# Attention output-projection bias moved from a PE accumulation step to GpSimd adds on the residual, with its load, semaphores and set-up code

A Trainium2 kernel in raw Bass, reviewed for correctness before it was run.

## The reference

~~~python
import numpy as np
import jax
import jax.numpy as jnp
def _softmax(x, axis=-1):
    return jax.nn.softmax(x, axis=axis)
def _gelu(x):
    return jax.nn.gelu(x, approximate=True)
def _silu(x):
    return jax.nn.silu(x)
def _sigmoid(x):
    return jax.nn.sigmoid(x)
def _layernorm(x, axis=-1, eps=1e-05):
    m = jnp.mean(x, axis=axis, keepdims=True)
    v = jnp.var(x, axis=axis, keepdims=True)
    return (x - m) / jnp.sqrt(v + eps)
def _scatter_add(tgt, idx, src, axis=0):
    return tgt.at[idx].add(src)
def _segment_sum(src, seg, n):
    return jax.ops.segment_sum(src, seg, n)
kernel_name = 'mk_macaron_d1_jaxref_r4_fb561a'
def setup_inputs(seed: int=0):
    np.random.seed(seed)
    _w = jnp.asarray
    def _L0_attn_setup():
        import jax, jax.numpy as jnp
        import numpy as np
        HEADS = 16
        key = jax.random.key(seed)
        k1, k2, k3 = jax.random.split(key, 3)
        B, N, C = (4, 1024, 256)
        x = jax.random.normal(k1, (B, N, C), dtype=jnp.float32)
        w_qkv = jax.random.normal(k2, (3 * C, C), dtype=jnp.float32) * C ** (-0.5)
        w_proj = jax.random.normal(k3, (C, C), dtype=jnp.float32) * C ** (-0.5)
        b_proj = jnp.zeros((C,), dtype=jnp.float32)
        return {'x': x, 'w_qkv': w_qkv, 'w_proj': w_proj, 'b_proj': b_proj}
    _L0_attn_in = _L0_attn_setup()
    def _L0_ffn_setup():
        import jax, jax.numpy as jnp
        import numpy as np
        DIM = 256
        E = 16
        TOPK = 2
        G = 4
        TOPK_G = 2
        INTER = 128
        N_SHARED = 2
        ROUTE_SCALE = 1.0
        def _gate(xf, gate_w, gate_b):
            scores = xf @ gate_w.T
            scores = jax.nn.softmax(scores.astype(jnp.float32), axis=-1)
            orig = scores
            scores = scores + gate_b
            T = xf.shape[0]
            sg = scores.reshape(T, G, E // G)
            group_scores = jax.lax.top_k(sg, 2)[0].sum(-1)
            _, gidx = jax.lax.top_k(group_scores, TOPK_G)
            keep = jax.nn.one_hot(gidx, G).sum(axis=1) > 0
            sg = jnp.where(keep[:, :, None], sg, -jnp.inf)
            scores = sg.reshape(T, E)
            _, idx = jax.lax.top_k(scores, TOPK)
            weights = jnp.take_along_axis(orig, idx, axis=1)
            weights = (weights * ROUTE_SCALE).astype(xf.dtype)
            return (weights, idx)
        key = jax.random.key(seed)
        ks = jax.random.split(key, 16)
        s = lambda fan_in: 1.0 / np.sqrt(fan_in)
        inp = {'x': jax.random.normal(ks[0], (4, 256, DIM), dtype=jnp.float32), 'gate_w': jax.random.normal(ks[1], (E, DIM), dtype=jnp.float32) * s(DIM), 'gate_b': jnp.zeros((E,), dtype=jnp.float32), 'We1': jax.random.normal(ks[2], (E, DIM, INTER), dtype=jnp.float32) * s(DIM), 'be1': jnp.zeros((E, INTER), dtype=jnp.float32), 'We2': jax.random.normal(ks[3], (E, INTER, DIM), dtype=jnp.float32) * s(INTER), 'be2': jnp.zeros((E, DIM), dtype=jnp.float32), 'We3': jax.random.normal(ks[4], (E, DIM, INTER), dtype=jnp.float32) * s(DIM), 'be3': jnp.zeros((E, INTER), dtype=jnp.float32), 'ws1': jax.random.normal(ks[5], (DIM, N_SHARED * INTER), dtype=jnp.float32) * s(DIM), 'bs1': jnp.zeros((N_SHARED * INTER,), dtype=jnp.float32), 'ws2': jax.random.normal(ks[6], (N_SHARED * INTER, DIM), dtype=jnp.float32) * s(N_SHARED * INTER), 'bs2': jnp.zeros((DIM,), dtype=jnp.float32), 'ws3': jax.random.normal(ks[7], (DIM, N_SHARED * INTER), dtype=jnp.float32) * s(DIM), 'bs3': jnp.zeros((N_SHARED * INTER,), dtype=jnp.float32)}
        return inp
    _L0_ffn_in = _L0_ffn_setup()
    _d = {'L0_attn_x': _L0_attn_in['x'], 'L0_attn_w_qkv': _L0_attn_in['w_qkv'], 'L0_attn_w_proj': _L0_attn_in['w_proj'], 'L0_attn_b_proj': _L0_attn_in['b_proj'], 'L0_ffn_gate_w': _L0_ffn_in['gate_w'], 'L0_ffn_gate_b': _L0_ffn_in['gate_b'], 'L0_ffn_We1': _L0_ffn_in['We1'], 'L0_ffn_be1': _L0_ffn_in['be1'], 'L0_ffn_We2': _L0_ffn_in['We2'], 'L0_ffn_be2': _L0_ffn_in['be2'], 'L0_ffn_We3': _L0_ffn_in['We3'], 'L0_ffn_be3': _L0_ffn_in['be3'], 'L0_ffn_ws1': _L0_ffn_in['ws1'], 'L0_ffn_bs1': _L0_ffn_in['bs1'], 'L0_ffn_ws2': _L0_ffn_in['ws2'], 'L0_ffn_bs2': _L0_ffn_in['bs2'], 'L0_ffn_ws3': _L0_ffn_in['ws3'], 'L0_ffn_bs3': _L0_ffn_in['bs3']}
    _x0 = _d['L0_attn_x']
    _d['L0_attn_x'] = jax.random.normal(jax.random.fold_in(jax.random.key(seed), 1), (8, 1024, 256), dtype=_x0.dtype)
    del _x0
    return _d
def reference(L0_attn_x, L0_attn_w_qkv, L0_attn_w_proj, L0_attn_b_proj, L0_ffn_gate_w, L0_ffn_gate_b, L0_ffn_We1, L0_ffn_be1, L0_ffn_We2, L0_ffn_be2, L0_ffn_We3, L0_ffn_be3, L0_ffn_ws1, L0_ffn_bs1, L0_ffn_ws2, L0_ffn_bs2, L0_ffn_ws3, L0_ffn_bs3):
    def _L0_attn_ref(x, w_qkv, w_proj, b_proj):
        import jax, jax.numpy as jnp
        import numpy as np
        HEADS = 16
        B, N, C = x.shape
        H = HEADS
        D = C // H
        qkv = x @ w_qkv.T
        q, k, v = jnp.split(qkv, 3, axis=-1)
        def to_bhdn(t):
            return t.reshape(B, N, H, D).transpose(0, 2, 3, 1)
        q = jax.nn.relu(to_bhdn(q))
        k = jax.nn.relu(to_bhdn(k))
        v = to_bhdn(v)
        eps = jnp.finfo(q.dtype).eps
        ksum = k.sum(axis=-1)
        z = 1.0 / (jnp.einsum('bhd,bhdn->bhn', ksum, q) + eps)
        context = jnp.einsum('bhdn,bhen->bhde', v, k)
        out = jnp.einsum('bhde,bhen->bhdn', context, q)
        out = out * z[:, :, None, :]
        out = out.transpose(0, 3, 1, 2).reshape(B, N, C)
        return out @ w_proj.T + b_proj
    def _L0_ffn_ref(x, gate_w, gate_b, We1, be1, We2, be2, We3, be3, ws1, bs1, ws2, bs2, ws3, bs3):
        import jax, jax.numpy as jnp
        import numpy as np
        DIM = 256
        E = 16
        TOPK = 2
        G = 4
        TOPK_G = 2
        INTER = 128
        N_SHARED = 2
        ROUTE_SCALE = 1.0
        def _gate(xf, gate_w, gate_b):
            scores = xf @ gate_w.T
            scores = jax.nn.softmax(scores.astype(jnp.float32), axis=-1)
            orig = scores
            scores = scores + gate_b
            T = xf.shape[0]
            sg = scores.reshape(T, G, E // G)
            group_scores = jax.lax.top_k(sg, 2)[0].sum(-1)
            _, gidx = jax.lax.top_k(group_scores, TOPK_G)
            keep = jax.nn.one_hot(gidx, G).sum(axis=1) > 0
            sg = jnp.where(keep[:, :, None], sg, -jnp.inf)
            scores = sg.reshape(T, E)
            _, idx = jax.lax.top_k(scores, TOPK)
            weights = jnp.take_along_axis(orig, idx, axis=1)
            weights = (weights * ROUTE_SCALE).astype(xf.dtype)
            return (weights, idx)
        shape = x.shape
        xf = x.reshape(-1, DIM)
        weights, idx = _gate(xf, gate_w, gate_b)
        combine = (jax.nn.one_hot(idx, E, dtype=xf.dtype) * weights[..., None]).sum(1)
        h1 = jnp.einsum('td,edi->tei', xf, We1) + be1
        h3 = jnp.einsum('td,edi->tei', xf, We3) + be3
        h = jax.nn.silu(h1) * h3
        yo = jnp.einsum('tei,eid->ted', h, We2) + be2
        y = jnp.einsum('te,ted->td', combine, yo)
        z = jax.nn.silu(xf @ ws1 + bs1) * (xf @ ws3 + bs3) @ ws2 + bs2
        return (y + z).reshape(shape)
    x = L0_attn_x
    x = x + 0.5 * _L0_ffn_ref(_layernorm(x, axis=-1), L0_ffn_gate_w, L0_ffn_gate_b, L0_ffn_We1, L0_ffn_be1, L0_ffn_We2, L0_ffn_be2, L0_ffn_We3, L0_ffn_be3, L0_ffn_ws1, L0_ffn_bs1, L0_ffn_ws2, L0_ffn_bs2, L0_ffn_ws3, L0_ffn_bs3)
    x = x + _L0_attn_ref(_layernorm(x, axis=-1), L0_attn_w_qkv, L0_attn_w_proj, L0_attn_b_proj)
    x = x + 0.5 * _L0_ffn_ref(_layernorm(x, axis=-1), L0_ffn_gate_w, L0_ffn_gate_b, L0_ffn_We1, L0_ffn_be1, L0_ffn_We2, L0_ffn_be2, L0_ffn_We3, L0_ffn_be3, L0_ffn_ws1, L0_ffn_bs1, L0_ffn_ws2, L0_ffn_bs2, L0_ffn_ws3, L0_ffn_bs3)
    return x
_drawn_inputs = setup_inputs
def setup_inputs(seed=0):
    import zlib
    import numpy as np
    out = dict(_drawn_inputs(seed))
    spreads = {'L0_attn_b_proj': (0.0, 0.1),
     'L0_ffn_gate_b': (0.0, 0.1),
     'L0_ffn_be1': (0.0, 0.556),
     'L0_ffn_be2': (0.0, 0.343),
     'L0_ffn_be3': (0.0, 0.547),
     'L0_ffn_bs1': (0.0, 0.1),
     'L0_ffn_bs2': (0.0, 0.1),
     'L0_ffn_bs3': (0.0, 0.1)}
    factors = {}
    for name, (base, spread) in spreads.items():
        noise = np.random.default_rng([zlib.crc32(name.encode()), seed]).standard_normal(out[name].shape)
        drawn = base * np.exp(spread * noise) if base else spread * noise
        out[name] = jnp.asarray(drawn.astype(out[name].dtype))
    for name, factor in factors.items():
        out[name] = (out[name] * factor).astype(out[name].dtype)
    return out
~~~

## The kernel before

This version passed the check below.

Parts that the change does not touch are left out, as marked.

~~~python
from contextlib import ExitStack
import numpy as np
import concourse.bass as bass
from concourse import mybir
FP32, BF16 = mybir.dt.float32, mybir.dt.bfloat16
I32, U32 = mybir.dt.int32, mybir.dt.uint32
ALU, ACT, AX = mybir.AluOpType, mybir.ActivationFunctionType, mybir.AxisListType
P = 128
BATCHES, SEQ, C = 8, 1024, 256
TOKENS = BATCHES * SEQ
NT = SEQ // P
KC = C // P
E, GROUPS, INTER = 16, 4, 128
PER_GROUP = E // GROUPS
SHARED = 2 * INTER
HALF = SEQ // 2
HEADS, HD = 16, 16
CH = P // HD
LN_EPS = 1e-5
EPS = float(np.finfo(np.float32).eps)
ROW = C + 3
REGION = TOKENS + P
TILES = 2 * TOKENS // P + E - 1
SPARE = E * REGION
SPARE_TILES = TILES - 2 * TOKENS // P
XG_ROWS = SPARE + SPARE_TILES * P
TQ = P * 2
BE2, BS2 = 0, E * C
BPROJ = BS2 + C
NBIAS = BPROJ + C
SLOTS = 8
YSLOTS = 3
RB = 3
XS = 3
EARLY = 3
PIECES = 2
FSLOTS = 6
PIECE = NT * C // PIECES
LAYERS = 2
PAIRS = NT // 2
# ... lines 41 to 58 left out
def allocate(nc, ctx):
    m = Names()
    def sb(name, shape, dt=FP32):
        return ctx.enter_context(nc.sbuf_tensor(name, shape, dt))
    m.xres = sb("xres", [P, BATCHES, NT, C])
    m.w13 = sb("w13", [P, E * KC * 2 * INTER])
    m.w2 = sb("w2", [P, E * C])
    m.b13 = sb("b13", [P, 2 * INTER])
    m.tile_b13 = sb("tile_b13", [P, 2, TILES])
    m.bias_rows = sb("bias_rows", [P, C], BF16)
    m.be2 = sb("be2", [P, E * C])
    m.gate_w = sb("gate_w", [P, KC, E])
    m.gate_b = sb("gate_b", [P, E])
    m.ws1 = sb("ws1", [P, KC, SHARED])
    m.ws3 = sb("ws3", [P, KC, SHARED])
    m.ws2 = sb("ws2", [P, KC, C])
    m.bs1 = sb("bs1", [P, KC])
    m.bs3 = sb("bs3", [P, KC])
    m.w_att = sb("w_att", [P, KC * 4 * C])
    m.w_qkv = m.w_att[:, 0:KC * 3 * C].rearrange("p (c n) -> p c n", c=KC)
    m.w_proj = m.w_att[:, KC * 3 * C:].rearrange("p (c n) -> p c n", c=KC)
    m.ident = sb("ident", [P, P])
    m.ones3 = sb("ones3", [P, P], BF16)
    m.ones_b = sb("ones_b", [P, P], BF16)
    m.before = sb("before", [P, P], BF16)
    m.rev = sb("rev", [P, E])
    m.earlier = sb("earlier", [P, GROUPS, GROUPS])
    m.region0 = sb("region0", [P, E])
    m.rev_part = sb("rev_part", [P, 1])
    m.tile_no = sb("tile_no", [P, 2])
    m.head_mask = sb("head_mask", [P, P])
    m.minus_half = sb("minus_half", [P, NT])
# ... lines 91 to 128 left out
    m.slot_f = sb("slot_f", [P, 2, NT])
    m.slots = sb("slots", [P, XS, 2, NT], U32)
    m.sel = sb("sel", [P, NT + 1, E], BF16)
    m.carry = sb("carry", [P, E])
# ... lines 133 to 159 left out
    m.bank = [ctx.enter_context(nc.psum_tensor(f"bank{i}", [P, 512], FP32)) for i in range(8)]
# ... lines 161 to 171 left out
    m.xnTs = [part.rearrange("p (c n) -> p c n", c=KC)
              for part in (m.xn[:, :, :].rearrange("p i c -> p (i c)"), m.xnT[:, :, :].rearrange("p c n -> p (c n)"),
                           m.w_att[:, :], m.w2[:, 0:KC * SEQ], m.w2[:, KC * SEQ:2 * KC * SEQ],
                           m.w13[:, 2 * NT * ROW:2 * NT * ROW + KC * SEQ], m.w13[:, NT * ROW:NT * ROW + KC * SEQ],
# ... lines 176 to 184 left out
    m.rsilu = m.att[:, RB * KC * C:RB * (KC * C + P)].rearrange("p (n w) -> p n w", n=RB)
    m.ry = m.xn
    m.table = m.att[0:1, NT * ROW:NT * ROW + 2 * TQ].bitcast(I32)
    m.gT = m.work.rearrange("p (g m n) -> p g m n", g=2, m=2)
    m.silu = sb("silu", [P, 2, HALF])
    m.kq = m.work.rearrange("p (i n) -> p i n", i=NT)
    m.ylq = m.rows[:, 0:YSLOTS * 4 * C].rearrange("p (s k n) -> p s k n", s=YSLOTS, k=2)
    m.m_sb = m.rows[:, YSLOTS * 4 * C:YSLOTS * 4 * C + KC * C].rearrange("p (c n) -> p c n", c=KC)
    m.ksum_part = m.rows[:, YSLOTS * 4 * C + KC * C:YSLOTS * 4 * C + 2 * KC * C].rearrange("p (h n) -> p h n", h=2)
    return m
PARTS = 6 * BATCHES + 1
LEAD = (0, EARLY)
FIRST = ((0, 5, 9, 14, 18, 23, 27, 32, 37), (0, 5, 9, 14, 18, 23))
HELD = ((44, 46, 48), (35, *range(37, PARTS)))
TAIL = tuple(tuple(n for n in range(FIRST[L][-1], PARTS) if n not in HELD[L]) for L in range(LAYERS))
UPS, DOWNS = (4 * 7 + 2, 4 * 14), (PAIRS * 7 + 2, PAIRS * 14)
HELD_UP, HELD_DOWN = ((7, 2), (14, 0)), ((7, 1), (14, 0))
BIASED = (7, 6, 0, 1, 2, 3, 4, 5)
# ... lines 203 to 225 left out
        return 0, "up", 0
    b, k = divmod(n - 1, 6)
    return ((b, "up", 1), (b, "up", 2), (b, "down", 0), (b, "up", 3), (b + 1, "up", 0), (b, "down", 1))[k]
def slot_uses(L, n):
    return len(range(n, TILES * (L + 1), SLOTS))
def program(nc, m, d, sem):
    s = Names()
    s.passed = sem("waits_passed")
    s.pool_steps, s.dve_steps = sem("pool_steps"), sem("dve_steps")
    s.bias_loaded, s.bias_split, s.bias_bounced = sem("bias_loaded"), sem("bias_split"), sem("bias_bounced")
    s.rows_zeroed, s.bias_placed = sem("rows_zeroed"), sem("bias_placed")
    s.x_first, s.first_stats, s.first_rstd, s.first_nmr = (
        sem(f"first_half_{name}") for name in ("in", "stats", "rstd", "nmr"))
    s.x_in = [sem(f"x_in{b}") for b in range(BATCHES)]
    s.weights_in, s.experts_in, s.att_weights_in = sem("ffn_weights_in"), sem("experts_in"), sem("att_weights_in")
    s.spare_out, s.setup_done = sem("spare_out"), sem("setup_done")
    s.stats_ready, s.rstd_ready, s.nmr_ready = sem("stats_ready"), sem("rstd_ready"), sem("nmr_ready")
    s.xn_half, s.xT_ready, s.xT_copied = sem("xn_half"), sem("xT_ready"), sem("xT_copied")
    s.logits_ready, s.shift_ready, s.exp_ready = sem("logits_ready"), sem("shift_ready"), sem("exp_ready")
    s.sel_ready, s.rank_ready, s.rank_read = sem("sel_ready"), sem("rank_ready"), sem("rank_read")
# ... lines 246 to 258 left out
    s.combined, s.a_stats_ready, s.a_rstd_ready = sem("combined"), sem("a_stats_ready"), sem("a_rstd_ready")
    s.a_nmr_ready, s.a_xn_half = sem("a_nmr_ready"), sem("a_xn_half")
    s.a_xT_ready, s.a_xT_copied = sem("a_xT_ready"), sem("a_xT_copied")
    s.k_ready, s.k_copied, s.g_ready, s.g_copied = sem("k_ready"), sem("k_copied"), sem("g_ready"), sem("g_copied")
# ... lines 263 to 267 left out
    s.ay_ready, s.ay_added = sem("ay_ready"), sem("ay_added")
    s.routed_in = [sem(f"routed_in{n}") for n in range(YSLOTS)]
    s.f_loaded = [sem(f"f_loaded{n}") for n in range(FSLOTS)]
    s.f_added, s.f_stored = sem("f_added"), sem("f_stored")
    s.weighted, s.f_weighted = sem("weighted"), sem("f_weighted")
    ffn_loads = ((m.gate_w[:], d.gate_w), (m.gate_b[:], d.gate_b), (m.ws1[:], d.ws1), (m.ws3[:], d.ws3),
                 (m.ws2[:], d.ws2), (m.bs1[:], d.bs1), (m.bs3[:], d.bs3))
    expert_loads = ((m.w13[:], d.w13), (m.w2[:], d.w2), (m.b13[0:E, :], d.be13))
    att_loads = ((m.w_qkv, d.w_qkv), (m.w_proj, d.w_proj))
    nb = NBIAS // P
    bias_f, bias_r = m.xn[:, 0, 0:nb], m.xn[:, 1, 0:nb]
    bias_p = m.xn[:, 2, :].bitcast(BF16)[:, 0:3 * nb].rearrange("p (k n) -> p k n", k=3)
    xT_ps, logits_ps, y_ps, h1_ps, h3_ps = m.bank[0], m.bank[1], m.bank[2:4], m.bank[4:6], m.bank[6:8]
    logits = logits_ps[:, 0:NT * E].rearrange("p (i e) -> p i e", e=E)
    ranks_at = [bank[:, 0:(NT + 1) * E] for bank in (xT_ps, logits_ps)]
    rT_ps, ry_ps, rh_ps = m.bank[0:2], (m.bank[2], m.bank[3], m.bank[7]), m.bank[4:4 + RB]
    axT_ps, k_ps, g_ps, q_ps, ctx_ps = m.bank[0:2], m.bank[2:4], m.bank[4], m.bank[5:7], m.bank[7]
    ay_ps = (ctx_ps, g_ps)
    gram_ps = (g_ps, ctx_ps)
    def x_tiles(b, i, n):
        return m.xres[:, b, i:i + n, :].rearrange("p i c -> p (i c)")
    def piece(n):
        b, h = divmod(n, PIECES)
# ... lines 291 to 299 left out
    with nc.Block() as block:
        @block.sync
        def _(sp):
            xv = d.x.rearrange("b (p j) c -> b p (j c)", p=P)
            def load_x(b):
                sp.dma_start(m.xres[:, b, :, :].rearrange("p j c -> p (j c)"), xv[b]).then_inc(s.x_in[b], 16)
            def pads(L):
                sp.wait_ge(s.pads_ready, L + 1)
# ... lines 308 to 312 left out
            def load_rows(L):
# ... lines 314 to 317 left out
                for i in range(TILES):
                    t = L * TILES + i
                    if i == SLOTS:
                        sp.wait_ge(s.y_ready, DOWNS[L])
                        sp.dma_start(m.be2[:, 0:E * C // 2], be2[0:E * C // 2].rearrange("(o c) -> o c", o=1)
                                     .to_broadcast([P, E * C // 2])).then_inc(s.be2_in, 16)
                    wait(sp, s.rT_ready, t + 1 - SLOTS)
                    wait(sp, s.rmeta_ready, t + 1 - SLOTS)
                    apart(sp, s.passed)
                    row = sp.value_load(m.table[0:1, TQ + i:TQ + i + 1], min_val=0, max_val=XG_ROWS - P)
                    sp.dma_start(m.rin[:, t % SLOTS, :], d.xg[bass.ds(row, P), :]).then_inc(s.rows_in[t % SLOTS], 16)
            def all_routed(L):
                for n in range(SLOTS):
                    sp.wait_ge(s.rows_out[n], 16 * slot_uses(L, n))
            be2 = d.biases[BE2:BE2 + E * C]
            yv = d.yt.rearrange("(k b p j) c -> b p k (j c)", k=2, b=BATCHES, p=P)
            sp.dma_start(m.half_bs2[:], d.biases[BS2:BS2 + C].rearrange("(o c) -> o c", o=1).to_broadcast([P, C])
                         ).then_inc(s.bs2_in, 16)
            sp.dma_start(bias_f, d.biases.rearrange("(p f) -> p f", p=P)).then_inc(s.bias_loaded, 16)
            sp.wait_ge(s.x_first, 16)
            load_x(1)
            sp.wait_ge(s.bias_split, 3)
            sp.dma_start(d.bias_parts.rearrange("k (p f) -> p k f", p=P), bias_p).then_inc(s.bias_bounced, 16)
            load_x(2)
            sp.wait_ge(s.bias_bounced, 16)
            sp.wait_ge(s.rows_zeroed, 1)
            sp.dma_start(m.bias_rows[0:3, :], d.bias_parts[:, BPROJ:BPROJ + C]).then_inc(s.bias_placed, 16)
            for b in range(3, BATCHES):
                load_x(b)
            for dst, src in expert_loads:
                sp.dma_start(dst, src).then_inc(s.experts_in, 16)
            sp.dma_start(m.be2[:, E * C // 2:], be2[E * C // 2:].rearrange("(o c) -> o c", o=1)
                         .to_broadcast([P, E * C // 2])).then_inc(s.be2_in, 16)
            sp.wait_ge(s.setup_done, 1)
            for i in range(SPARE_TILES):
                sp.dma_start(d.xg[SPARE + i * P:SPARE + (i + 1) * P, :], m.pad[:]).then_inc(s.spare_out, 16)
            pads(0)
# ... lines 355 to 383 left out
            sp.wait_ge(s.f_stored, 16 * BATCHES * PIECES)
        @block.tensor
        def _(pe):
            def transpose(r, n):
# ... lines 388 to 396 left out
                for j in range(4):
                    last = nc.tensor.transpose(xT_ps[:, j * P:(j + 1) * P],
                                               m.xs[buffer_of(r)][:, 4 * g + j, c * P:(c + 1) * P], m.ident[:])
                last.then_inc(s.xT_ready, 1)
            def gate(r, i):
# ... lines 402 to 407 left out
                for c in range(KC):
                    last = nc.tensor.matmul(logits_ps[:, i * E:(i + 1) * E], xnT[:, c, i * P:(i + 1) * P],
                                            m.gate_w[:, c, :], start=c == 0, stop=c == KC - 1)
                if i == NT - 1:
# ... lines 412 to 532 left out
            def experts(L):
# ... lines 534 to 538 left out
                for i in range(-2, TILES + 2):
# ... lines 540 to 559 left out
                    if routed(i - 2):
# ... lines 561 to 564 left out
                        nc.tensor.matmul(ry_ps[y % RB][:, 0:C], m.rgT[:, y % RB, :],
                                         m.w2[:, bass.ds(e, C)], start=True, stop=True).then_inc(s.ry_ready, 1)
            def a_transpose(b, n):
                g, c = divmod(n, KC)
                pe.wait_ge(s.a_xn_half, 2 * b + g + 1)
                wait(pe, s.a_xT_copied, 4 * b + n - (b == 0))
                if b == 0 and n == 0:
# ... lines 572 to 587 left out
            def gram(b, i):
# ... lines 589 to 593 left out
                for c in range(KC):
                    last = nc.tensor.matmul(gram_ps[c][:, 0:C], m.xn[:, i, c * P:(c + 1) * P], m.kq[:, i, :],
                                            start=i == 0, stop=i == NT - 1)
                if i == NT - 1:
                    last.then_inc(s.g_ready, 1)
            def queries(b, p):
# ... lines 600 to 603 left out
                for t in range(2):
                    i = 2 * p + t
                    for c in range(KC):
                        last = nc.tensor.matmul(q_ps[p % 2][:, t * C:(t + 1) * C], m.xnT[:, c, i * P:(i + 1) * P],
                                                m.w_qkv[:, c, 0:C], start=c == 0, stop=c == KC - 1)
                last.then_inc(s.q_ready, 1)
            def spread_ksum(b):
                pe.wait_ge(s.ksum_ready, 2 * b + 2)
                pe.wait_ge(s.g_copied, 2 * b + 2)
                for h in range(2):
                    last = nc.tensor.matmul(ctx_ps[:, 0:C], m.ones_f[:], m.ksum_part[:, h, :],
                                            start=h == 0, stop=h == 1)
                last.then_inc(s.ksum_spread, 1)
            def context(b):
                pe.wait_ge(s.ksum_copied, b + 1)
                for c in range(KC):
                    for q in range(KC):
                        last = nc.tensor.matmul(ctx_ps[:, C + c * P:C + (c + 1) * P],
                                                m.w_qkv[:, q, 2 * C + c * P:2 * C + (c + 1) * P],
                                                m.g_sb[:, q, c * P:(c + 1) * P], start=q == 0, stop=q == KC - 1)
                last.then_inc(s.ctx_ready, 1)
            def mixer(b):
                pe.wait_ge(s.ctx_masked, b + 1)
                for c in range(KC):
                    last = nc.tensor.matmul(g_ps[:, c * C:(c + 1) * C], m.ctx_sb[:, c, :], m.w_proj[:, c, :],
                                            start=True, stop=True)
                last.then_inc(s.mixer_ready, 1)
            def transpose_q(b, p):
# ... lines 632 to 636 left out
                for t in range(2):
                    for c in range(KC):
                        n = t * KC + c
                        last = nc.tensor.transpose(q_ps[p % 2][:, n * P:(n + 1) * P],
                                                   m.kq[:, 2 * p + t, c * P:(c + 1) * P], m.ident[:])
                last.then_inc(s.qT_ready, 1)
            def outputs(b, p):
                pe.wait_ge(s.qT_copied, PAIRS * b + p + 1)
                pe.wait_ge(s.mixer_copied, b + 1)
                if p >= 2:
                    pe.wait_ge(s.ay_added, PAIRS * b + p - 1)
                for t in range(2):
                    out = ay_ps[p % 2][:, t * C:(t + 1) * C]
                    for c in range(KC):
                        n = t * KC + c
                        nc.tensor.matmul(out, m.qT_sb[:, p % 2, n * P:(n + 1) * P], m.m_sb[:, c, :],
                                         start=c == 0, stop=False)
                    last = nc.tensor.matmul(out, m.ones3[:], m.bias_rows[:], start=False, stop=True)
                last.then_inc(s.ay_ready, 1)
            pe.wait_ge(s.setup_done, 1)
            for n in range(4):
                transpose(0, n)
            pe.wait_ge(s.weights_in, 16 * len(ffn_loads))
            route(0)
            experts(0)
            for n in HELD[0]:
                shared(0, n)
            pe.wait_ge(s.att_weights_in, 16 * len(att_loads))
            pe.wait_ge(s.bias_placed, 16)
            for n in range(4):
                a_transpose(0, n)
            keys(0, 0)
            keys(0, 1)
            for b in range(BATCHES):
                more = b + 1 < BATCHES
                fresh, ranked = early_in(b, 0), early_in(b, 1)
                def early_transpose(n):
                    if fresh is not None:
# ... lines 675 to 715 left out
        def _(act):
            def normalise(r, tiles=range(NT)):
# ... lines 718 to 725 left out
                for i in tiles:
                    last = nc.scalar.activation(m.xs[buffer_of(r)][:, i, 0:C], m.xres[:, b, i, :], ACT.Identity,
                                                bias=own.nmr[:, i:i + 1], scale=own.rstd[:, i:i + 1])
                    if i % PAIRS == PAIRS - 1:
                        last.then_inc(s.xn_half, 1)
            def copy_xT(r, n):
                g, c = divmod(n, KC)
                act.wait_ge(s.xT_ready, 4 * r + n + 1)
                if XS <= r < BATCHES:
                    act.wait_ge(s.h3_ready, 4 * (r - XS) + 4)
                elif r == 0:
                    act.wait_ge(s.bias_bounced, 16)
                elif r == BATCHES + EARLY:
                    act.wait_ge(s.scattered[XS + 1], rows_sent(BATCHES + 1))
                elif r == BATCHES + EARLY + 1:
                    act.wait_ge(s.scattered[XS], rows_sent(BATCHES + 2))
                if r > BATCHES + EARLY:
                    act.wait_ge(s.ay_ready, BATCHES * PAIRS)
                nc.scalar.copy(m.xnTs[xnT_of(r)][:, c, g * HALF:(g + 1) * HALF], xT_ps[:]).then_inc(s.xT_copied, 1)
            def shared(L, n):
                b, kind, u = part_of(n)
                if b == BATCHES or kind == "down":
                    return
                mi = u % 2
# ... lines 750 to 837 left out
            def a_normalise(b, tiles):
                act.wait_ge(s.a_nmr_ready, b + 1)
                wait(act, s.g_ready, b)
                for i in tiles:
                    last = nc.scalar.activation(m.xn[:, i, :], m.xres[:, b, i, :], ACT.Identity,
                                                bias=m.nmr[:, i:i + 1], scale=m.rstd[:, i:i + 1])
                    if i % PAIRS == PAIRS - 1:
                        last.then_inc(s.a_xn_half, 1)
            def a_copy_xT(b, n):
                g, c = divmod(n, KC)
# ... lines 848 to 864 left out
            def copy_qT(b, p):
                act.wait_ge(s.qT_ready, PAIRS * b + p + 1)
                wait(act, s.ay_ready, PAIRS * b + p - 1)
                nc.scalar.copy(m.qT_sb[:, p % 2, :], q_ps[p % 2][:]).then_inc(s.qT_copied, 1)
            x0_in = d.x.rearrange("b (p j) c -> b p (j c)", p=P)[0]
            for h in range(2):
# ... lines 871 to 893 left out
            for b in range(BATCHES):
# ... lines 895 to 923 left out
                act.wait_ge(s.mixer_ready, b + 1)
                nc.scalar.copy(m.m_sb.rearrange("p c n -> p (c n)"), g_ps[:]).then_inc(s.mixer_copied, 1)
                for p in range(PAIRS):
                    copy_qT(b, p)
# ... lines 928 to 942 left out
        def _(dve):
            TT, TR = nc.vector.tensor_tensor, nc.vector.tensor_reduce
            ch = Chain(dve, s.dve_steps)
            def per_tile(ap):
                return ap.rearrange("p (i o) -> p i o", o=1).to_broadcast([P, NT, E])
            def per_expert(ap):
                return ap[:].rearrange("p (o e) -> p o e", o=1).to_broadcast([P, NT, E])
            def stats(b, tiles, own=m.own):
# ... lines 951 to 1021 left out
            def choices(r):
                dve.wait_ge(s.logits_ready, r + 1)
                ch.then(TR(m.mx[:], logits, AX.X, ALU.max))
                TT(m.sh[:], logits, per_tile(m.mx[:]), ALU.subtract).then_inc(s.shift_ready, 1)
                yield
                dve.wait_ge(s.exp_ready, r + 1)
# ... lines 1028 to 1231 left out
            def a_negate_mean(b):
                dve.wait_ge(s.a_rstd_ready, b + 1)
                wait(dve, s.a_xn_half, 2 * b)
                nc.vector.scalar_tensor_tensor(m.nmr[:], m.mv[:, :, 0], -1.0, m.rstd[:], ALU.mult,
                                               ALU.mult).then_inc(s.a_nmr_ready, 1)
# ... lines 1237 to 1250 left out
            def scale(b, p):
# ... lines 1252 to 1254 left out
                ch.then(TT(m.prod_q.rearrange("p (t n) -> p t n", t=2), q,
                           m.ksum.rearrange("p (o n) -> p o n", o=1).to_broadcast([P, 2, C]), ALU.mult))
                ch.then(TR(m.den[:], m.prod_q.rearrange("p (h d) -> p h d", d=HD), AX.X, ALU.add))
                ch.then(nc.vector.tensor_scalar(m.den[:], m.den[:], EPS, None, ALU.add))
                ch.then(nc.vector.reciprocal(m.z[:], m.den[:]))
                q = q.rearrange("p t (h d) -> p (t h) d", d=HD)
                TT(q, q, m.z[:].rearrange("p (h o) -> p h o", o=1).to_broadcast([P, 2 * HEADS, HD]),
                   ALU.mult).then_inc(s.q_scaled, 1)
                dve.wait_ge(s.q_scaled, PAIRS * b + p + 1)
            def add(b, p):
                dve.wait_ge(s.ay_ready, PAIRS * b + p + 1)
                x = x_tiles(b, 2 * p, 2)
                TT(x, x, ay_ps[p % 2][:], ALU.add).then_inc(s.ay_added, 1)
            nc.vector.memset(m.bias_rows[:, :].bitcast(U32), 0).then_inc(s.rows_zeroed, 1)
            dve.wait_ge(s.bias_loaded, 16)
            nc.vector.tensor_copy(bias_p[:, 0], bias_f).then_inc(s.bias_split, 1)
            dve.wait_ge(s.bias_split, 1)
            ch.then(TT(bias_r, bias_f, bias_p[:, 0], ALU.subtract))
            nc.vector.tensor_copy(bias_p[:, 1], bias_r).then_inc(s.bias_split, 1)
            dve.wait_ge(s.bias_split, 2)
            ch.then(TT(bias_f, bias_r, bias_p[:, 1], ALU.subtract))
            nc.vector.tensor_copy(bias_p[:, 2], bias_f).then_inc(s.bias_split, 1)
            ch.did(nc.vector.memset(m.ones_b[:], 1.0))
            ch.then(nc.vector.memset(m.sel[:], 0.0))
            def half_stats(h, arrived, ready):
                tiles = slice(h * PAIRS, (h + 1) * PAIRS)
                dve.wait_ge(arrived, 16)
                stats(0, range(h * PAIRS, (h + 1) * PAIRS))
                ch.settle()
                for i in range(h * PAIRS, (h + 1) * PAIRS):
                    last = nc.vector.bn_aggr(m.mv[:, i, :], m.stat[:, i, :])
# ... lines 1286 to 1315 left out
            for b in range(BATCHES):
# ... lines 1317 to 1369 left out
                if b == 0:
                    route_stats(BATCHES)
                elif following is not None:
                    negate_mean(following)
            negate_mean(BATCHES + EARLY + 1)
            route(1)
            experts(1)
            for n in range(BATCHES * PIECES):
# ... lines 1378 to 1385 left out
                TT(x, x, y[:, 1, :], ALU.add).then_inc(s.f_added, 1)
        @block.gpsimd
        def _(pool):
            ch = Chain(pool, s.pool_steps)
            small = dict(allow_small_or_imprecise_dtypes=True)
            def rstd(r):
                pool.wait_ge(s.stats_ready, r + 1)
                wait(pool, s.xn_half, 2 * r)
                apart(pool, s.passed)
                own = tiles_of(r)
                nc.gpsimd.tensor_tensor(own.rstd[:, :], own.ve[:, :], m.minus_half[:], ALU.pow).then_inc(s.rstd_ready, 1)
            def a_rstd(b):
                pool.wait_ge(s.a_stats_ready, b + 1)
                wait(pool, s.a_xn_half, 2 * b)
                apart(pool, s.passed)
                nc.gpsimd.tensor_tensor(m.rstd[:], m.ve[:], m.minus_half[:], ALU.pow).then_inc(s.a_rstd_ready, 1)
            def let_through(L, n, half):
                b, kind, k = part_of(n)
                r = L * BATCHES + b
                if kind == "up":
                    pool.wait_ge((s.h1_ready, s.h3_ready)[half], 4 * r + k + 1)
                else:
                    pool.wait_ge(s.y_ready, PAIRS * r + 2 * k + half + 1)
            def send(r, k, i):
                nc.gpsimd.indirect_dma_start(
                    out=d.xg, out_offset=bass.IndirectOffsetOnAxis(ap=m.slots[:, slots_of(r), k, i:i + 1], axis=0),
                    in_=m.xs[buffer_of(r)][:, i, :], in_offset=None).then_inc(s.scattered[buffer_of(r)], 16)
            def scatter(r, k):
                L, b = divmod(r, BATCHES)
                n = FIRST[L][b - LEAD[L]]
                for i in range(NT):
                    send(r, k, i)
                    if i == 3:
                        let_through(L, n + ((3, 6) if b == LEAD[L] else (1, 3))[k], k)
            def early_scatter(r, b):
                pool.wait_ge(s.meta_written, r + 1)
                pool.wait_ge(s.slots_ready, r + 1)
                for j in range(2 * NT):
                    if j < NT:
                        pool.wait_ge(s.k_ready, NT * b + j + 1)
                    elif j < NT + PAIRS:
                        pool.wait_ge(s.q_ready, PAIRS * b + j - NT + 1)
                    else:
                        pool.wait_ge(s.qT_ready, PAIRS * b + j - NT - PAIRS + 1)
                    apart(pool, s.passed)
                    send(r, j // NT, j % NT)
                    if b == BATCHES - 1 and j == 3:
                        rstd(BATCHES + EARLY)
                    if b == BATCHES - 1 and j == NT - 1:
                        rstd(BATCHES + EARLY + 1)
                    if b < BATCHES - 1 and j == NT - 1:
                        a_rstd(b + 1)
            def route(L):
                for b in range(LEAD[L], BATCHES):
                    r = L * BATCHES + b
                    pool.wait_ge(s.meta_written, r + 1)
                    pool.wait_ge(s.slots_ready, r + 1)
                    if b > LEAD[L]:
                        let_through(L, FIRST[L][b - LEAD[L] + 1], 0)
                    apart(pool, s.passed)
                    scatter(r, 0)
                    if r == BATCHES + EARLY:
                        rstd(r + 2)
                    elif b + 3 < BATCHES:
                        rstd(r + 3)
                    scatter(r, 1)
                    if r == BATCHES + EARLY:
                        rstd(r + 3)
            def add_bias(L, j):
                b, j = BIASED[j // (2 * NT)], j % (2 * NT)
                c = j % 2 * P
                x = m.xres[:, b, j // 2, c:c + P]
                last = nc.gpsimd.tensor_tensor(x, x, m.half_bs2[:, c:c + P], ALU.add)
                if j == 2 * NT - 1:
                    last.then_inc(s.bias_added, 1)
            def experts(L):
                for i in range(TILES):
                    t = L * TILES + i
                    n = t % SLOTS
                    pool.wait_ge(s.ry_scaled, t + 1)
                    pool.wait_ge(s.rmeta_ready, t + 1)
                    apart(pool, s.passed)
                    nc.gpsimd.indirect_dma_start(
                        out=d.yt, out_offset=bass.IndirectOffsetOnAxis(ap=m.rdest[:, n:n + 1], axis=0),
                        in_=m.ry[:, n, :], in_offset=None,
                        bounds_check=last_row, oob_is_err=False).then_inc(s.rows_out[n], 16)
                    if i == 0:
                        pool.wait_ge(s.y_added, DOWNS[L])
                    if i % 3 < 2:
                        add_bias(L, 2 * (i // 3) + i % 3)
                    else:
                        pool.wait_ge(s.rh_ready, min(t + 4, TILES * (L + 1)))
            ch.did(nc.gpsimd.memset(m.minus_half[:], -0.5))
            ch.did(nc.gpsimd.memset(m.ident[:], 0.0))
            ch.did(nc.gpsimd.memset(m.ones3[:], 0.0))
            ch.did(nc.gpsimd.memset(m.before[:], 0.0))
            ch.did(nc.gpsimd.memset(m.earlier[:], 0.0))
            ch.did(nc.gpsimd.memset(m.head_mask[:], 1.0))
            ch.did(nc.gpsimd.memset(m.ones_f[:], 1.0))
            ch.did(nc.gpsimd.memset(m.pad[:], 0.0))
            ch.did(nc.gpsimd.iota(m.rev[:], [[-1, E]], base=E, channel_multiplier=0, **small))
            ch.did(nc.gpsimd.iota(m.region0[:], [[REGION, E]], base=0, channel_multiplier=0, **small))
            ch.did(nc.gpsimd.iota(m.rev_part[:], [[1, 1]], base=E, channel_multiplier=-1, **small))
            ch.did(nc.gpsimd.iota(m.tile_no[:], [[P, 2]], base=0, channel_multiplier=1, **small))
            ch.did(nc.gpsimd.iota(m.tok[:], [[SEQ, BATCHES], [1, NT]], base=0, channel_multiplier=NT, **small))
            ch.settle()
            ch.did(nc.gpsimd.affine_select(out=m.ident[:], in_=m.ident[:], compare_op=ALU.not_equal, fill=1.0,
                                           base=0, pattern=[[-1, P]], channel_multiplier=1))
            ch.did(nc.gpsimd.affine_select(out=m.ones3[:], in_=m.ones3[:], compare_op=ALU.is_ge, fill=1.0,
                                           base=-3, pattern=[[0, P]], channel_multiplier=1))
            ch.did(nc.gpsimd.affine_select(out=m.before[:], in_=m.before[:], compare_op=ALU.is_ge, fill=1.0,
                                           base=0, pattern=[[-1, P]], channel_multiplier=1))
            ch.did(nc.gpsimd.affine_select(out=m.earlier[:], in_=m.earlier[:], compare_op=ALU.is_ge, fill=1.0,
                                           base=0, pattern=[[-1, GROUPS], [1, GROUPS]], channel_multiplier=0))
            hm = m.head_mask[:].rearrange("p (h d) -> p h d", d=HD)
            ch.did(nc.gpsimd.affine_select(out=hm, in_=hm, compare_op=ALU.is_ge, fill=0.0, base=0,
                                           pattern=[[-HD, CH], [0, HD]], channel_multiplier=1))
            ch.did(nc.gpsimd.memset(m.pad[:, C:C + 1], float(2 * TOKENS)))
            ch.did(nc.gpsimd.memset(m.pad[:, C + 1:C + 3], -1.0))
            ch.settle()
            ch.then(nc.gpsimd.affine_select(out=hm, in_=hm, compare_op=ALU.is_ge, fill=0.0, base=HD - 1,
                                            pattern=[[HD, CH], [0, HD]], channel_multiplier=-1))
            pool.sem_inc(s.setup_done, 1)
            last_row = pool.to_reg(2 * TOKENS - 1)
            for h, arrived, ready in ((0, s.first_stats, s.first_rstd), (1, s.stats_ready, s.rstd_ready)):
                pool.wait_ge(arrived, 1)
                tiles = slice(h * PAIRS, (h + 1) * PAIRS)
                nc.gpsimd.tensor_tensor(m.rstd[:, tiles], m.ve[:, tiles], m.minus_half[:, tiles], ALU.pow
                                        ).then_inc(ready, 1)
            rstd(1)
            rstd(2)
            pool.wait_ge(s.bs2_in, 16)
            ch.then(nc.gpsimd.tensor_scalar(m.half_bs2[:], m.half_bs2[:], 0.5, None, ALU.mult))
            route(0)
            experts(0)
            left = iter(range(2 * (TILES // 3) + min(TILES % 3, 2), 2 * NT * BATCHES))
            for _ in range(6):
                add_bias(0, next(left))
            a_rstd(0)
            for j in left:
                add_bias(0, j)
            for b in range(BATCHES):
                sent = early_in(b, 2)
                if sent is not None:
                    early_scatter(sent, b)
                else:
                    a_rstd(b + 1)
                if early_in(b + 1, 0) is not None:
                    rstd(early_in(b + 1, 0))
            route(1)
            experts(1)
            for j in range(2 * (TILES // 3) + min(TILES % 3, 2), 2 * NT * BATCHES):
                add_bias(1, j)
            for n in range(SLOTS):
                pool.wait_ge(s.rows_out[n], 16 * slot_uses(LAYERS - 1, n))
def build(nc, drams):
    d = Names()
# ... lines 1543 to 1550 left out
    d.bs1 = drams["bs1"]
    d.bs3 = drams["bs3"]
    d.w_qkv = drams["w_qkv"]
    d.w_proj = drams["w_proj"]
    d.be13 = drams["be13"]
    d.biases = drams["biases"]
    d.out = drams["out"]
    d.xg = nc.dram_tensor("expert_rows", (XG_ROWS, ROW), FP32, kind="Internal").ap()
    d.yt = nc.dram_tensor("routed_rows", (2 * TOKENS, C), FP32, kind="Internal").ap()
    d.bias_parts = nc.dram_tensor("bias_parts", (3, NBIAS), BF16, kind="Internal").ap()
    with ExitStack() as ctx:
        m = allocate(nc, ctx)
        def sem(name):
            return ctx.enter_context(nc.semaphore(name))
        program(nc, m, d, sem)
def kernel(**inputs):
    import concourse.bacc as _bacc
    from concourse.bass_utils import run_bass_kernel_spmd as _run
    a = {n: np.ascontiguousarray(v) for n, v in inputs.items()}
# ... lines 1570 to 1573 left out
    laid = {
# ... lines 1575 to 1586 left out
        "be13": np.concatenate([a[f + "be1"], a[f + "be3"]], axis=1),
        "biases": np.concatenate([a[f + "be2"].reshape(-1), a[f + "bs2"], a["L0_attn_b_proj"]]),
    }
    nc = _bacc.Bacc("TRN2", target_bir_lowering=False, num_devices=1)
    arrays = {}
    drams = {}
    for name, v in laid.items():
        v = np.ascontiguousarray(v)
        arrays[f"in_{name}"] = v
        drams[name] = nc.dram_tensor(f"in_{name}", v.shape, mybir.dt.from_np(v.dtype), kind="ExternalInput").ap()
    drams["out"] = nc.dram_tensor("out_0", (BATCHES, SEQ, C), FP32, kind="ExternalOutput").ap()
# ... lines 1598 to 1601 left out
~~~

## The change

The projection bias used to be split into three bf16 parts, bounced through DRAM and added by a third matmul in every output group. The new version loads the fp32 bias once, broadcast to all partitions, and lets GpSimd add it to the residual tiles of batch `b` after the attention layernorm has read them. VectorE then adds the projection result on top. This shortens the PE output groups, removes the start-up bounce and frees the start of the x loads from those waits.

~~~diff
--- before.py
+++ after.py
@@ -64,9 +64,9 @@
     m.w13 = sb("w13", [P, E * KC * 2 * INTER])
     m.w2 = sb("w2", [P, E * C])
     m.b13 = sb("b13", [P, 2 * INTER])
     m.tile_b13 = sb("tile_b13", [P, 2, TILES])
-    m.bias_rows = sb("bias_rows", [P, C], BF16)
+    m.b_proj = sb("b_proj", [P, C])
     m.be2 = sb("be2", [P, E * C])
     m.gate_w = sb("gate_w", [P, KC, E])
     m.gate_b = sb("gate_b", [P, E])
     m.ws1 = sb("ws1", [P, KC, SHARED])
@@ -77,9 +77,8 @@
     m.w_att = sb("w_att", [P, KC * 4 * C])
     m.w_qkv = m.w_att[:, 0:KC * 3 * C].rearrange("p (c n) -> p c n", c=KC)
     m.w_proj = m.w_att[:, KC * 3 * C:].rearrange("p (c n) -> p c n", c=KC)
     m.ident = sb("ident", [P, P])
-    m.ones3 = sb("ones3", [P, P], BF16)
     m.ones_b = sb("ones_b", [P, P], BF16)
     m.before = sb("before", [P, P], BF16)
     m.rev = sb("rev", [P, E])
     m.earlier = sb("earlier", [P, GROUPS, GROUPS])
@@ -231,10 +230,9 @@
 def program(nc, m, d, sem):
     s = Names()
     s.passed = sem("waits_passed")
     s.pool_steps, s.dve_steps = sem("pool_steps"), sem("dve_steps")
-    s.bias_loaded, s.bias_split, s.bias_bounced = sem("bias_loaded"), sem("bias_split"), sem("bias_bounced")
-    s.rows_zeroed, s.bias_placed = sem("rows_zeroed"), sem("bias_placed")
+    s.b_proj_in, s.b_proj_added = sem("b_proj_in"), sem("b_proj_added")
     s.x_first, s.first_stats, s.first_rstd, s.first_nmr = (
         sem(f"first_half_{name}") for name in ("in", "stats", "rstd", "nmr"))
     s.x_in = [sem(f"x_in{b}") for b in range(BATCHES)]
     s.weights_in, s.experts_in, s.att_weights_in = sem("ffn_weights_in"), sem("experts_in"), sem("att_weights_in")
@@ -273,11 +271,8 @@
     ffn_loads = ((m.gate_w[:], d.gate_w), (m.gate_b[:], d.gate_b), (m.ws1[:], d.ws1), (m.ws3[:], d.ws3),
                  (m.ws2[:], d.ws2), (m.bs1[:], d.bs1), (m.bs3[:], d.bs3))
     expert_loads = ((m.w13[:], d.w13), (m.w2[:], d.w2), (m.b13[0:E, :], d.be13))
     att_loads = ((m.w_qkv, d.w_qkv), (m.w_proj, d.w_proj))
-    nb = NBIAS // P
-    bias_f, bias_r = m.xn[:, 0, 0:nb], m.xn[:, 1, 0:nb]
-    bias_p = m.xn[:, 2, :].bitcast(BF16)[:, 0:3 * nb].rearrange("p (k n) -> p k n", k=3)
     xT_ps, logits_ps, y_ps, h1_ps, h3_ps = m.bank[0], m.bank[1], m.bank[2:4], m.bank[4:6], m.bank[6:8]
     logits = logits_ps[:, 0:NT * E].rearrange("p (i e) -> p i e", e=E)
     ranks_at = [bank[:, 0:(NT + 1) * E] for bank in (xT_ps, logits_ps)]
     rT_ps, ry_ps, rh_ps = m.bank[0:2], (m.bank[2], m.bank[3], m.bank[7]), m.bank[4:4 + RB]
@@ -332,18 +327,12 @@
             be2 = d.biases[BE2:BE2 + E * C]
             yv = d.yt.rearrange("(k b p j) c -> b p k (j c)", k=2, b=BATCHES, p=P)
             sp.dma_start(m.half_bs2[:], d.biases[BS2:BS2 + C].rearrange("(o c) -> o c", o=1).to_broadcast([P, C])
                          ).then_inc(s.bs2_in, 16)
-            sp.dma_start(bias_f, d.biases.rearrange("(p f) -> p f", p=P)).then_inc(s.bias_loaded, 16)
+            sp.dma_start(m.b_proj[:], d.biases[BPROJ:BPROJ + C].rearrange("(o c) -> o c", o=1).to_broadcast([P, C])
+                         ).then_inc(s.b_proj_in, 16)
             sp.wait_ge(s.x_first, 16)
-            load_x(1)
-            sp.wait_ge(s.bias_split, 3)
-            sp.dma_start(d.bias_parts.rearrange("k (p f) -> p k f", p=P), bias_p).then_inc(s.bias_bounced, 16)
-            load_x(2)
-            sp.wait_ge(s.bias_bounced, 16)
-            sp.wait_ge(s.rows_zeroed, 1)
-            sp.dma_start(m.bias_rows[0:3, :], d.bias_parts[:, BPROJ:BPROJ + C]).then_inc(s.bias_placed, 16)
-            for b in range(3, BATCHES):
+            for b in range(1, BATCHES):
                 load_x(b)
             for dst, src in expert_loads:
                 sp.dma_start(dst, src).then_inc(s.experts_in, 16)
             sp.dma_start(m.be2[:, E * C // 2:], be2[E * C // 2:].rearrange("(o c) -> o c", o=1)
@@ -648,11 +637,10 @@
                 for t in range(2):
                     out = ay_ps[p % 2][:, t * C:(t + 1) * C]
                     for c in range(KC):
                         n = t * KC + c
-                        nc.tensor.matmul(out, m.qT_sb[:, p % 2, n * P:(n + 1) * P], m.m_sb[:, c, :],
-                                         start=c == 0, stop=False)
-                    last = nc.tensor.matmul(out, m.ones3[:], m.bias_rows[:], start=False, stop=True)
+                        last = nc.tensor.matmul(out, m.qT_sb[:, p % 2, n * P:(n + 1) * P], m.m_sb[:, c, :],
+                                                start=c == 0, stop=c == KC - 1)
                 last.then_inc(s.ay_ready, 1)
             pe.wait_ge(s.setup_done, 1)
             for n in range(4):
                 transpose(0, n)
@@ -661,9 +649,8 @@
             experts(0)
             for n in HELD[0]:
                 shared(0, n)
             pe.wait_ge(s.att_weights_in, 16 * len(att_loads))
-            pe.wait_ge(s.bias_placed, 16)
             for n in range(4):
                 a_transpose(0, n)
             keys(0, 0)
             keys(0, 1)
@@ -732,10 +719,8 @@
                 g, c = divmod(n, KC)
                 act.wait_ge(s.xT_ready, 4 * r + n + 1)
                 if XS <= r < BATCHES:
                     act.wait_ge(s.h3_ready, 4 * (r - XS) + 4)
-                elif r == 0:
-                    act.wait_ge(s.bias_bounced, 16)
                 elif r == BATCHES + EARLY:
                     act.wait_ge(s.scattered[XS + 1], rows_sent(BATCHES + 1))
                 elif r == BATCHES + EARLY + 1:
                     act.wait_ge(s.scattered[XS], rows_sent(BATCHES + 2))
@@ -1261,20 +1246,12 @@
                 TT(q, q, m.z[:].rearrange("p (h o) -> p h o", o=1).to_broadcast([P, 2 * HEADS, HD]),
                    ALU.mult).then_inc(s.q_scaled, 1)
                 dve.wait_ge(s.q_scaled, PAIRS * b + p + 1)
             def add(b, p):
+                dve.wait_ge(s.b_proj_added, b + 1)
                 dve.wait_ge(s.ay_ready, PAIRS * b + p + 1)
                 x = x_tiles(b, 2 * p, 2)
                 TT(x, x, ay_ps[p % 2][:], ALU.add).then_inc(s.ay_added, 1)
-            nc.vector.memset(m.bias_rows[:, :].bitcast(U32), 0).then_inc(s.rows_zeroed, 1)
-            dve.wait_ge(s.bias_loaded, 16)
-            nc.vector.tensor_copy(bias_p[:, 0], bias_f).then_inc(s.bias_split, 1)
-            dve.wait_ge(s.bias_split, 1)
-            ch.then(TT(bias_r, bias_f, bias_p[:, 0], ALU.subtract))
-            nc.vector.tensor_copy(bias_p[:, 1], bias_r).then_inc(s.bias_split, 1)
-            dve.wait_ge(s.bias_split, 2)
-            ch.then(TT(bias_f, bias_r, bias_p[:, 1], ALU.subtract))
-            nc.vector.tensor_copy(bias_p[:, 2], bias_f).then_inc(s.bias_split, 1)
             ch.did(nc.vector.memset(m.ones_b[:], 1.0))
             ch.then(nc.vector.memset(m.sel[:], 0.0))
             def half_stats(h, arrived, ready):
                 tiles = slice(h * PAIRS, (h + 1) * PAIRS)
@@ -1416,8 +1393,15 @@
                 for i in range(NT):
                     send(r, k, i)
                     if i == 3:
                         let_through(L, n + ((3, 6) if b == LEAD[L] else (1, 3))[k], k)
+            def add_b_proj(b, parts):
+                for j in parts:
+                    c = j % 2 * P
+                    x = m.xres[:, b, j // 2, c:c + P]
+                    last = nc.gpsimd.tensor_tensor(x, x, m.b_proj[:, c:c + P], ALU.add)
+                    if j == 2 * NT - 1:
+                        last.then_inc(s.b_proj_added, 1)
             def early_scatter(r, b):
                 pool.wait_ge(s.meta_written, r + 1)
                 pool.wait_ge(s.slots_ready, r + 1)
                 for j in range(2 * NT):
@@ -1428,8 +1412,10 @@
                     else:
                         pool.wait_ge(s.qT_ready, PAIRS * b + j - NT - PAIRS + 1)
                     apart(pool, s.passed)
                     send(r, j // NT, j % NT)
+                    if j < NT:
+                        add_b_proj(b, range(2 * j, 2 * j + 2))
                     if b == BATCHES - 1 and j == 3:
                         rstd(BATCHES + EARLY)
                     if b == BATCHES - 1 and j == NT - 1:
                         rstd(BATCHES + EARLY + 1)
@@ -1476,9 +1462,8 @@
                     else:
                         pool.wait_ge(s.rh_ready, min(t + 4, TILES * (L + 1)))
             ch.did(nc.gpsimd.memset(m.minus_half[:], -0.5))
             ch.did(nc.gpsimd.memset(m.ident[:], 0.0))
-            ch.did(nc.gpsimd.memset(m.ones3[:], 0.0))
             ch.did(nc.gpsimd.memset(m.before[:], 0.0))
             ch.did(nc.gpsimd.memset(m.earlier[:], 0.0))
             ch.did(nc.gpsimd.memset(m.head_mask[:], 1.0))
             ch.did(nc.gpsimd.memset(m.ones_f[:], 1.0))
@@ -1490,10 +1475,8 @@
             ch.did(nc.gpsimd.iota(m.tok[:], [[SEQ, BATCHES], [1, NT]], base=0, channel_multiplier=NT, **small))
             ch.settle()
             ch.did(nc.gpsimd.affine_select(out=m.ident[:], in_=m.ident[:], compare_op=ALU.not_equal, fill=1.0,
                                            base=0, pattern=[[-1, P]], channel_multiplier=1))
-            ch.did(nc.gpsimd.affine_select(out=m.ones3[:], in_=m.ones3[:], compare_op=ALU.is_ge, fill=1.0,
-                                           base=-3, pattern=[[0, P]], channel_multiplier=1))
             ch.did(nc.gpsimd.affine_select(out=m.before[:], in_=m.before[:], compare_op=ALU.is_ge, fill=1.0,
                                            base=0, pattern=[[-1, P]], channel_multiplier=1))
             ch.did(nc.gpsimd.affine_select(out=m.earlier[:], in_=m.earlier[:], compare_op=ALU.is_ge, fill=1.0,
                                            base=0, pattern=[[-1, GROUPS], [1, GROUPS]], channel_multiplier=0))
@@ -1523,13 +1506,16 @@
                 add_bias(0, next(left))
             a_rstd(0)
             for j in left:
                 add_bias(0, j)
+            pool.wait_ge(s.b_proj_in, 16)
             for b in range(BATCHES):
                 sent = early_in(b, 2)
+                pool.wait_ge(s.a_xn_half, 2 * b + 2)
                 if sent is not None:
                     early_scatter(sent, b)
                 else:
+                    add_b_proj(b, range(2 * NT))
                     a_rstd(b + 1)
                 if early_in(b + 1, 0) is not None:
                     rstd(early_in(b + 1, 0))
             route(1)
@@ -1556,9 +1542,8 @@
     d.biases = drams["biases"]
     d.out = drams["out"]
     d.xg = nc.dram_tensor("expert_rows", (XG_ROWS, ROW), FP32, kind="Internal").ap()
     d.yt = nc.dram_tensor("routed_rows", (2 * TOKENS, C), FP32, kind="Internal").ap()
-    d.bias_parts = nc.dram_tensor("bias_parts", (3, NBIAS), BF16, kind="Internal").ap()
     with ExitStack() as ctx:
         m = allocate(nc, ctx)
         def sem(name):
             return ctx.enter_context(nc.semaphore(name))
~~~

## The check

The check is the build for the chip, then a run in the instruction-level simulator with its race detector on. The run must end, and the outputs must be finite and agree with the reference within bounds. The ways it can end:

A. it passes
B. a data race: two accesses to the same memory (SBUF, PSUM or DRAM) that nothing orders, a PSUM bank conflict among them
C. a semaphore race: a wait that different increments can meet, or an increment or clear that is not ordered with a wait and can change what the wait sees
D. deadlock or hang: instructions wait on each other for ever, whether the build finds the cycle, the simulator stops, or the run times out
E. NaN or inf turns up in an output or on the way
F. wrong values: finite, but they differ from the reference by more than the check allows
G. a read of memory that was never written or still holds another tile's data, or an access out of bounds
H. the build refuses the kernel: no space, an operand or instruction that the hardware rules do not allow, or a check of the builder such as low-precision accumulation
I. the chip stops the program with an error

## The review, before the run

**Residual tiles `m.xres[:, b]` (highest risk).** Three engines touch them in this phase.
- ACT reads them in `a_normalise`, and VectorE reads them for the attention statistics.
- Pool now rewrites them in `add_b_proj`, and VectorE rewrites them in `add`.
- ACT read before Pool write: `pool.wait_ge(s.a_xn_half, 2 * b + 2)`. `a_normalise` increments at `i == 3` and `i == 7`, so two per batch, and 2b+2 covers both halves of batch b.
- Statistics read before Pool write: Pool itself passed `a_stats_ready` in `a_rstd(b)`, and the normalise follows from it.
- Pool write before VectorE add: `dve.wait_ge(s.b_proj_added, b + 1)`.
- Keys, queries and the gram matrix use `xn` and `xnT`, so they never see the early bias.

**Counts.** `add_b_proj` increments only at `j == 2 * NT - 1` = 15.
- The plain branch runs `range(16)`.
- The early branch runs pairs (2j, 2j+1) for j = 0..7 and ends on 15.
- Each batch therefore increments once, eight in all, from Pool only and in order.
- One increment on the last add covers the earlier ones. The GPSIMD page of the Trainium skill says each core works through its own 16 partitions, and the semaphore needs all eight cores. `add_bias` already relies on the same pattern.

**Deadlock.** VectorE `add(b, 0)` now depends on Pool.
- Plain branch: Pool needs only `a_xn_half`, which `a_rstd(b + 1)` already waited for.
- Early branch (a non-None `early_in(b, 2)`): Pool needs `meta_written`, `slots_ready` and `k_ready` up to 8b+8. Keys precede outputs on PE. The last bias part comes at j = 7, before any `q_ready` or `qT_ready` wait, so `outputs` waiting on `ay_added` closes no loop.
- At b = 7, `rstd(BATCHES + EARLY)` sits at j = 3, ahead of bias parts 8..15. It needs `stats_ready` 12 from VectorE. If those statistics followed `add(7, 0)`, the two engines would wait on each other. The statistics read batch 3, finished long before, and Pool asks for them in the key phase, where earlier trips ask for `a_stats_ready`. They are very likely before the adds, but the VectorE lines are not shown.
- The metadata of the early batch is ranked one trip earlier (`early_in(b, 1)`) than it is sent. It should be ready before trip b.
- `negate_mean(following)` already holds VectorE until Pool's end-of-trip `rstd` at b = 2 and 4.

**PSUM groups.** With KC = 2, `start=c == 0, stop=c == KC - 1` opens and closes each half. The second half's start clears the bank's written bits but not its data, as the PSUM page of the Trainium skill explains. The first half is complete by then. `last` is now the c = 1 matmul, so `ay_ready` still fires once per pair.

**Removed waits.** `bias_bounced` in `copy_xT(0)` protected temporaries in `m.xn`, which are gone. `bias_split`, `rows_zeroed` and `bias_placed` guarded only the bounce and `bias_rows`. The x loads 1..7 go to distinct regions with separate semaphores.

**New buffer.** `m.b_proj` has no alias in the shown code. Its broadcast load copies the `half_bs2` form, and Pool waits `b_proj_in` 16 before first use.

**Numerics.** The sum is the same up to fp32 ordering, and the bias is now exact fp32.

**Build.** `bias_rows` (512 B) and `ones3` (256 B) become 1024 B per partition, so SBUF grows by 256 B. The visible tensors are large (`xres` 64 KiB, `w13` 32 KiB, `w2` and `be2` 16 KiB each) and many others are aliased. The SBUF page of the Trainium skill gives about 208 KiB usable, so the margin may be thin and cannot be totalled here. At b = 0 Pool passes two waits before a tensor op without the `apart` used elsewhere. VectorE and ACT do the same with two waits, and the old SP code did too before a DMA.

The place that deserves the least trust is Pool's order at b = 7 against VectorE's unseen statistics, together with the SBUF margin.

Chances: A 0.78, B 0.04, C 0.02, D 0.06, E 0.01, F 0.02, G 0.01, H 0.05, I 0.01.

Forecast: A.

## The result

The version passed the check. It also gave the right result on a Trainium2 chip.

## Why

The result shows that the version passes. The reasons below come from the printed code. No run with a part left out is shown, so each slip named here is not run.

**ACT reads the residual before Pool changes it.** The layernorm must see `x` without the projection bias. `a_normalise` reads `m.xres[:, b, i, :]` and increments `a_xn_half` at i = 3 and i = 7, two per batch. Before either branch of trip b, Pool runs `pool.wait_ge(s.a_xn_half, 2 * b + 2)`, so both halves have been read. The earlier `a_rstd(b)` waits only for 2b, so it could not stand in for the new wait. A bound of 2b + 1 would name only the first half, and in the plain branch Pool could then reach tiles 4 to 7 while ACT still reads them.

**Pool writes before VectorE adds.** Both engines rewrite the same residual bytes. VectorE passes `dve.wait_ge(s.b_proj_added, b + 1)` before its add. The increment sits at `j == 2 * NT - 1`, which is 15. The plain branch runs parts 0 to 15. The early branch runs parts 2j and 2j + 1 for j = 0 to 7, so its last part is also 15. Each batch therefore adds one, and `add(b, p)` waits for b + 1. If the early branch had stopped at part 14, the count would fall one short and VectorE would wait for ever.

**No cycle between Pool and VectorE.** In the early branch of `early_scatter`, the last bias part comes in trip j = 7. In code order it follows the `k_ready` waits, and it precedes the `q_ready` and `qT_ready` waits of j = 8 to 15. It also precedes `a_rstd(b + 1)` and `rstd(BATCHES + EARLY + 1)`, which fire after it in the same trip. PE's `outputs` waits on `ay_added` only from p = 2, and VectorE's adds need the bias parts. Had the bias parts sat in the second half of that loop, Pool would have depended on later attention steps of the same batch while holding the increment that VectorE's adds need.

At b = 7 one more call with waits comes before the last parts: `rstd(BATCHES + EARLY)` at j = 3 needs `stats_ready` 12 and `xn_half` 22. The run ended, so neither depends on work that VectorE puts behind its wait for batch 7. The lines that place that work are left out.

**PSUM groups.** With KC = 2, `start=c == 0, stop=c == KC - 1` opens on c = 0 and closes on c = 1. `last` is the c = 1 matmul of t = 1, so `ay_ready` still rises once per pair. The two halves of a bank run one after the other, and a start clears written bits rather than data, so the finished first half survives. Keeping the old `stop=False` on both matmuls would have left the groups without their closing flag.

**Values.** The bias slice `m.b_proj[:, c:c + P]` takes the same columns as the residual slice. It is the same on every partition, so the layout of tokens does not matter. Attention runs once per batch, and so does the bias add.

**Removed code.** The `bias_bounced` wait in `copy_xT` guarded temporaries in `m.xn` and goes with them. In the code printed, no wait on a removed semaphore remains. SBUF grows by 256 B per partition, and the build accepted it.

**Not settled.** The evidence does not show how much SBUF is left, or how close Pool's new work in trip 7 comes to VectorE's order.

## On a chip

A simulator pass may leave open effects of real timing. The bias adds are safe from one Pool core starting its next instruction while others still write the last, because each core reads and writes only its own 16 partitions; this rests on the GPSIMD page already named in the review and on the code. The reported chip run was right, but nothing shown says how many runs or timings it covered.

## The review in hindsight

The forecast was right. The deciding step was the pair of orders around the residual: "two per batch, and 2b+2 covers both halves of batch b", and then `b_proj_added` before VectorE's add. The count backed it: both branches end on part 15 and give one increment per batch.

The deadlock argument was also sound where the code is printed, since the last bias part comes at j = 7, before any `q_ready` wait. The review correctly left the `stats_ready` 12 wait at b = 7 and the SBUF margin as open risks. The run closed both.

One small gap is that the review names `stats_ready` 12 for `rstd(BATCHES + EARLY)` but not the `xn_half` 22 wait in the same call.

## What to carry to other kernels

When an add moves from a PE accumulation to another engine that updates a buffer in place, find every reader of the old value and make the new writer wait for all of them. Then make the next reader or writer wait for the new one, and count the increments on every branch. Place the new work in the code order of its engine, ahead of any wait that depends on what the next writer produces. Check too that the shortened matmul group still carries its start, its stop and its increment.
